# Splitting the low-part K subtraction between GpSimd and VectorE on every step, moving the Q projection to the other PSUM bank, and reordering TensorE work within a step

A Trainium2 kernel in raw Bass, reviewed for correctness before it was run.

## The reference

~~~python
import numpy as np
import jax
import jax.numpy as jnp
def _softmax(x, axis=-1):
    return jax.nn.softmax(x, axis=axis)
def _gelu(x):
    return jax.nn.gelu(x, approximate=True)
def _silu(x):
    return jax.nn.silu(x)
def _sigmoid(x):
    return jax.nn.sigmoid(x)
def _layernorm(x, axis=-1, eps=1e-05):
    m = jnp.mean(x, axis=axis, keepdims=True)
    v = jnp.var(x, axis=axis, keepdims=True)
    return (x - m) / jnp.sqrt(v + eps)
def _scatter_add(tgt, idx, src, axis=0):
    return tgt.at[idx].add(src)
def _segment_sum(src, seg, n):
    return jax.ops.segment_sum(src, seg, n)
kernel_name = 'mk_adj_resnorm_d1_adj_r2_9a4e15'
def setup_inputs(seed: int=0):
    np.random.seed(seed)
    _w = jnp.asarray
    def _rec_inputs():
        import jax
        import jax.numpy as jnp
        _gk = jax.random.key(seed)
        x = 7.22e-05 + 1 * jax.random.normal(jax.random.fold_in(_gk, 1), (128, 128, 512), jnp.float32)
        _a = jax.random.bernoulli(jax.random.fold_in(_gk, 2), 0.03125, (128, 128, 128))
        _a = jnp.logical_or(_a, jnp.eye(128, dtype=bool))
        adj = _a.astype(jnp.int32)
        return (x, adj)
    x, adj = _rec_inputs()
    def _L0_gnn_setup():
        import jax, jax.numpy as jnp
        import numpy as np
        import math
        D_MODEL = 512
        N_HEADS = 16
        D_HEAD = D_MODEL // N_HEADS
        B, S = (4, 1024)
        key = jax.random.key(seed)
        ks = jax.random.split(key, 10)
        x = jax.random.normal(ks[0], (B, S, D_MODEL), dtype=jnp.float32)
        mask = jax.random.randint(ks[1], (B, S, S), 0, 2, dtype=jnp.int32)
        eye = jnp.eye(S, dtype=jnp.int32)[None]
        mask = jnp.maximum(mask, eye)
        std = 1.0 / math.sqrt(D_MODEL)
        Wq = jax.random.normal(ks[2], (D_MODEL, D_MODEL), dtype=jnp.float32) * std
        Wk = jax.random.normal(ks[3], (D_MODEL, D_MODEL), dtype=jnp.float32) * std
        Wv = jax.random.normal(ks[4], (D_MODEL, D_MODEL), dtype=jnp.float32) * std
        Wo = jax.random.normal(ks[5], (D_MODEL, D_MODEL), dtype=jnp.float32) * std
        bq = jnp.zeros((D_MODEL,), dtype=jnp.float32)
        bk = jnp.zeros((D_MODEL,), dtype=jnp.float32)
        bv = jnp.zeros((D_MODEL,), dtype=jnp.float32)
        bo = jnp.zeros((D_MODEL,), dtype=jnp.float32)
        return {'x': x, 'mask': mask, 'Wq': Wq, 'bq': bq, 'Wk': Wk, 'bk': bk, 'Wv': Wv, 'bv': bv, 'Wo': Wo, 'bo': bo}
    _L0_gnn_all = _L0_gnn_setup()
    _L0_gnn_in = {k: v for k, v in _L0_gnn_all.items() if k in ('Wq', 'bq', 'Wk', 'bk', 'Wv', 'bv', 'Wo', 'bo')}
    del _L0_gnn_all
    return {'x': x, 'adj': adj, 'L0_gnn_Wq': _L0_gnn_in['Wq'], 'L0_gnn_bq': _L0_gnn_in['bq'], 'L0_gnn_Wk': _L0_gnn_in['Wk'], 'L0_gnn_bk': _L0_gnn_in['bk'], 'L0_gnn_Wv': _L0_gnn_in['Wv'], 'L0_gnn_bv': _L0_gnn_in['bv'], 'L0_gnn_Wo': _L0_gnn_in['Wo'], 'L0_gnn_bo': _L0_gnn_in['bo']}
def reference(x, adj, L0_gnn_Wq, L0_gnn_bq, L0_gnn_Wk, L0_gnn_bk, L0_gnn_Wv, L0_gnn_bv, L0_gnn_Wo, L0_gnn_bo):
    import jax
    import jax.numpy as jnp
    def _L0_gnn_ref(x, mask, Wq, bq, Wk, bk, Wv, bv, Wo, bo):
        import jax, jax.numpy as jnp
        import numpy as np
        import math
        D_MODEL = 512
        N_HEADS = 16
        D_HEAD = D_MODEL // N_HEADS
        B, S = (4, 1024)
        b, s, _ = x.shape
        scale = 1.0 / math.sqrt(D_HEAD)
        def heads(t):
            return t.reshape(b, s, N_HEADS, D_HEAD).transpose(0, 2, 1, 3)
        q = heads(x @ Wq + bq)
        k = heads(x @ Wk + bk)
        v = heads(x @ Wv + bv)
        scores = jnp.einsum('bhqd,bhkd->bhqk', q, k) * scale
        scores = jnp.where(mask[:, None] == 0, -jnp.inf, scores)
        attn = jax.nn.softmax(scores, axis=-1)
        out = jnp.einsum('bhqk,bhkd->bhqd', attn, v)
        out = out.transpose(0, 2, 1, 3).reshape(b, s, D_MODEL)
        return out @ Wo + bo
    x = _layernorm(x + _L0_gnn_ref(x, adj, L0_gnn_Wq, L0_gnn_bq, L0_gnn_Wk, L0_gnn_bk, L0_gnn_Wv, L0_gnn_bv, L0_gnn_Wo, L0_gnn_bo), axis=-1)
    return x
_drawn_inputs = setup_inputs
def setup_inputs(seed=0):
    import zlib
    import numpy as np
    out = dict(_drawn_inputs(seed))
    spreads = {'L0_gnn_bq': (0.0, 0.1),
     'L0_gnn_bk': (0.0, 0.1),
     'L0_gnn_bv': (0.0, 0.1),
     'L0_gnn_bo': (0.0, 0.1)}
    factors = {}
    for name, (base, spread) in spreads.items():
        noise = np.random.default_rng([zlib.crc32(name.encode()), seed]).standard_normal(out[name].shape)
        drawn = base * np.exp(spread * noise) if base else spread * noise
        out[name] = jnp.asarray(drawn.astype(out[name].dtype))
    for name, factor in factors.items():
        out[name] = (out[name] * factor).astype(out[name].dtype)
    return out
~~~

## The kernel before

This version passed the check below.

~~~python
from contextlib import ExitStack
import concourse.bass as bass
from concourse import mybir
ALU = mybir.AluOpType
ACT = mybir.ActivationFunctionType
F32 = mybir.dt.float32
F32R = mybir.dt.float32r
I32 = mybir.dt.int32
AX_X = mybir.AxisListType.X
P = 128
GB = 4
ROUND = 8
DH = 32
MASKED = -3.0e38
EPS = 1e-5
def gnn_attention(nc, x, adj, Wq, bq, Wk, bk, Wv, bv, Wo, bo, out):
    NB, S, D = x.shape
    KC = D // P
    H = D // DH
    HC = H // KC
    TOK = GB * S
    SCALE = float(DH) ** -0.5
    assert S == P and KC == GB == HC == 4 and NB % ROUND == 0
    FIRST, LAST = -ROUND, NB + 1
    BODY = 3
    ROUNDS = (NB - ROUND - BODY) // ROUND
    TAIL = BODY + ROUND * ROUNDS
    with ExitStack() as ctx:
        def sb(name, shape, dt=F32):
            return ctx.enter_context(nc.sbuf_tensor(name, shape, dt))
        def bank(name, shape):
            return ctx.enter_context(nc.psum_tensor(name, shape, F32))
        def sem(name):
            return ctx.enter_context(nc.semaphore(name))
        w_hi = [sb(f"w{w}_hi", [P, KC, D], F32R) for w in "kqvo"]
        w_lo = [sb(f"w{w}_lo", [P, KC, D], F32R) for w in "kqvo"]
        x_in = sb("x_in", [P, 2, TOK])
        xT_raw = sb("xT_raw", [P, TOK])
        xT_hi = [sb(f"xT_hi{i}", [P, KC, TOK], F32R) for i in range(2)]
        xT_lo = [sb(f"xT_lo{i}", [P, KC, TOK], F32R) for i in range(2)]
        qT = [sb(f"qT{i}", [P, KC, TOK]) for i in range(2)]
        q_hi = sb("q_hi", [P, KC, S], F32R)
        q_lo = sb("q_lo", [P, KC, S], F32R)
        k_blocks_hi = sb("k_blocks_hi", [P, KC, HC * S], F32R)
        k_blocks_lo = sb("k_blocks_lo", [P, KC, HC * S], F32R)
        kT = [sb(f"kT{i}", [P, KC, TOK]) for i in range(2)]
        v = sb("v", [P, ROUND, D])
        probs = [sb(f"probs{i}", [P, H, S]) for i in range(2)]
        probsT = sb("probsT", [P, 2 * HC, S])
        oT_hi = sb("oT_hi", [P, KC, S], F32R)
        oT_lo = sb("oT_lo", [P, KC, S], F32R)
        rows = sb("rows", [P, 2, D])
        adj_in = sb("adj_in", [P, 4, S], I32)
        mask_add = sb("mask_add", [P, 2, S])
        ident = sb("ident", [P, P])
        bq_col = sb("bq_col", [P, KC])
        bq_scaled = sb("bq_scaled", [P, KC])
        bk_col = sb("bk_col", [P, KC])
        bv_all = sb("bv_all", [P, D])
        bo_all = sb("bo_all", [P, D])
        neg_max = sb("neg_max", [P, 2, H])
        exp_sum = sb("exp_sum", [P, 2, H])
        inv_sum = sb("inv_sum", [P, 2, H])
        moments = sb("moments", [P, 2, 6])
        mean_var = sb("mean_var", [P, 2, 2])
        var_eps = sb("var_eps", [P, 2])
        rstd = sb("rstd", [P, 2])
        minus_half = sb("minus_half", [P, 1])
        eps = sb("eps", [P, 1])
        scores = bank("scores", [P, KC, HC * S])
        pT_bank = [bank(f"pT_bank{i}", [P, HC * S]) for i in range(2)]
        bank_a = bank("bank_a", [P, D])
        bank_b = bank("bank_b", [P, D])
        w_loaded = [[sem(f"w{w}_loaded{i}") for i in range(KC)] for w in "kqvo"]
        bqk_loaded, bv_loaded, bo_loaded = sem("bqk_loaded"), sem("bv_loaded"), sem("bo_loaded")
        x_loaded = [sem(f"x_loaded{i}") for i in range(2)]
        x_first_loaded = [sem(f"x_first_loaded{i}") for i in range(2)]
        adj_loaded = [sem(f"adj_loaded{i}") for i in range(4)]
        rows_loaded = [sem(f"rows_loaded{i}") for i in range(2)]
        rows_stored = [sem(f"rows_stored{i}") for i in range(2)]
        cleared = sem("cleared")
        ident_ready = sem("ident_ready")
        w_hi_ready, w_lo_ready = sem("w_hi_ready"), sem("w_lo_ready")
        bq_ready = sem("bq_ready")
        xT_done, xT_hi_ready, xT_lo_ready = sem("xT_done"), sem("xT_hi_ready"), sem("xT_lo_ready")
        q_done, q_ready = sem("q_done"), sem("q_ready")
        k_done, k_ready = sem("k_done"), sem("k_ready")
        v_done, v_ready = sem("v_done"), sem("v_ready")
        q_hi_ready, q_lo_ready, mask_ready = sem("q_hi_ready"), sem("q_lo_ready"), sem("mask_ready")
        o_hi_ready, o_lo_ready = sem("o_hi_ready"), sem("o_lo_ready")
        y_done, y_added, bo_added = sem("y_done"), sem("y_added"), sem("bo_added")
        moments_ready, mean_ready = sem("moments_ready"), sem("mean_ready")
        var_ready, rstd_ready, normed = sem("var_ready"), sem("rstd_ready"), sem("normed")
        k_hi_ready, k_lo_ready = sem("k_hi_ready"), sem("k_lo_ready")
        k_lo_ready_by_dve = sem("k_lo_ready_by_dve")
        scores_done, masked = sem("scores_done"), sem("masked")
        max_ready, exp_ready = sem("max_ready"), sem("exp_ready")
        inv_ready, probs_ready = sem("inv_ready"), sem("probs_ready")
        pT_done, pT_ready, o_done = sem("pT_done"), sem("pT_ready"), sem("o_done")
        def w_staged(w, c):
            return probs[w][:, HC * c:HC * (c + 1), :].rearrange("p h k -> p (h k)") if w < 2 else v[:, GB * (w - 2) + c, :]
        class Step:
            def __init__(self, n, u):
                self.n, self.u = n, u
                self.peeled = isinstance(n, int)
            def has(self, ahead):
                return not self.peeled or 0 <= ROUND * self.n + self.u + ahead < NB
            def no_projections_left(self):
                return self.peeled and ROUND * self.n + self.u + GB >= NB
            def slot(self, ahead, slots):
                return (self.u + ahead) % slots
            def group(self, ahead):
                return (self.u + ahead) // GB % 2
            def tokens(self, ahead):
                return slice((self.u + ahead) % GB * P, ((self.u + ahead) % GB + 1) * P)
            def fills(self, ahead, slots):
                return (ROUND // slots) * self.n + (self.u + ahead) // slots + 1
            def batch(self, ahead):
                return ROUND * self.n + (self.u + ahead)
        def wait(eng, semaphore, step, ahead, per=1, more=0):
            if step.peeled:
                upto = per * step.batch(ahead) + (more if per > 1 else 1)
                upto = min(upto, per * NB)
                if upto > 0:
                    eng.wait_ge(semaphore, upto)
            else:
                eng.wait_ge(semaphore, per * ROUND * step.n + (per * (step.u + ahead) + (more if per > 1 else 1)))
        def k_low_operands(st, j):
            rows_j, keys_j = slice(DH * j, DH * (j + 1)), slice(j * S, (j + 1) * S)
            return (k_blocks_lo[rows_j, :, keys_j], kT[st.group(1)][rows_j, :, st.tokens(1)],
                    k_blocks_hi[rows_j, :, keys_j].bitcast(F32))
        def v_bank(st):
            return bank_b if st.has(-1) else pT_bank[0]
        def run(eng, do_step):
            for s in range(FIRST, BODY):
                do_step(Step(s // ROUND, s % ROUND))
            with eng.Fori(0, ROUNDS) as n:
                for u in range(BODY, BODY + ROUND):
                    do_step(Step(n, u))
            for s in range(TAIL, LAST + 1):
                do_step(Step(s // ROUND, s % ROUND))
        block = ctx.enter_context(nc.Block())
        @block.sync
        def _(sp):
            def load_x(batch, c, dst, loaded):
                blocks = x[bass.ds(batch, GB)].rearrange("b (k t) (c q f) -> c q t (b k) f", t=DH, q=HC, f=DH)
                for q in range(HC):
                    sp.dma_start(dst[DH * q:DH * (q + 1), :].rearrange("t (b f) -> t b f", f=DH),
                                 blocks[c, q]).then_inc(loaded, 16)
            def load_weight(w, dram, chunks=range(KC)):
                for c in chunks:
                    sp.dma_start(w_staged(w, c), dram[c * P:(c + 1) * P, :]).then_inc(w_loaded[w][c], 16)
            for c in range(KC):
                load_x(0, c, x_in[:, c, :] if c < 2 else rows[:, c - 2, :],
                       x_loaded[c] if c < 2 else x_first_loaded[c - 2])
                load_weight(0, Wk, [c])
            sp.dma_start(bk_col[:], bk.rearrange("(c p) -> p c", p=P),
                         allow_slow_non_contiguous=True).then_inc(bqk_loaded, 16)
            sp.dma_start(bq_col[:], bq.rearrange("(c p) -> p c", p=P),
                         allow_slow_non_contiguous=True).then_inc(bqk_loaded, 16)
            load_weight(1, Wq)
            def step(st):
                u = st.u
                if st.has(-1):
                    slot = st.slot(-1, 2)
                    if st.peeled and st.batch(-1) < 2:
                        wait(sp, xT_done, st, 3)
                    else:
                        sp.wait_ge(rows_stored[slot], 16 * (st.fills(-1, 2) - 1))
                    sp.dma_start(rows[:, slot, :],
                                 x[bass.ds(st.batch(-1), 1)].rearrange("b t d -> t (b d)")
                                 ).then_inc(rows_loaded[slot], 16)
                c = (u + 2) % KC
                if st.has(10 - c) and not (st.peeled and st.batch(0) < FIRST + 2):
                    wait(sp, xT_done, st, 8)
                    load_x(st.batch(10 - c), c, x_in[:, c % 2, :], x_loaded[c % 2])
                if st.peeled and st.batch(0) == FIRST + 2:
                    load_weight(2, Wv)
                    sp.dma_start(bv_all[:], bv.partition_broadcast(P)).then_inc(bv_loaded, 16)
                if st.peeled and st.batch(0) == FIRST + 3:
                    load_weight(3, Wo)
                    sp.dma_start(bo_all[:], bo.partition_broadcast(P)).then_inc(bo_loaded, 16)
                if st.has(4):
                    slot = st.slot(4, 4)
                    wait(sp, mask_ready, st, 0)
                    sp.dma_start(adj_in[:, slot, :], adj[bass.ds(st.batch(4), 1)].rearrange("b q k -> q (b k)")
                                 ).then_inc(adj_loaded[slot], 16)
                if st.has(-2):
                    slot = st.slot(-2, 2)
                    wait(sp, normed, st, -2)
                    sp.dma_start(out[bass.ds(st.batch(-2), 1)].rearrange("b t d -> t (b d)"),
                                 rows[:, slot, :]).then_inc(rows_stored[slot], 16)
            run(sp, step)
            for slot in range(2):
                sp.wait_ge(rows_stored[slot], 16 * (NB // 2))
        @block.gpsimd
        def _(pool):
            nc.gpsimd.memset(ident[:], 0.0).then_inc(cleared, 1)
            nc.gpsimd.memset(minus_half[:], -0.5).then_inc(cleared, 1)
            nc.gpsimd.memset(eps[:], EPS).then_inc(cleared, 1)
            pool.wait_ge(cleared, 3)
            nc.gpsimd.affine_select(out=ident[:], in_=ident[:], compare_op=ALU.not_equal, fill=1.0, base=0,
                                    pattern=[[-1, P]], channel_multiplier=1).then_inc(ident_ready, 1)
            nc.gpsimd.memset(k_blocks_hi[:].bitcast(F32), 0.0).then_inc(cleared, 1)
            nc.gpsimd.memset(k_blocks_lo[:].bitcast(F32), 0.0).then_inc(cleared, 1)
            pool.wait_ge(cleared, 5)
            def k_low(st, heads, counts=1):
                for j in heads:
                    wait(pool, k_lo_ready, st, 1, per=4, more=counts * j)
                    wait(pool, k_hi_ready, st, 1, per=4, more=j + 1)
                    nc.gpsimd.tensor_tensor(*k_low_operands(st, j), ALU.subtract).then_inc(k_lo_ready, counts)
            def step(st):
                wait(pool, k_lo_ready, st, 0, per=4, more=4)
                if st.has(1):
                    pool.wait_ge(adj_loaded[st.slot(1, 4)], 16 * st.fills(1, 4))
                    wait(pool, masked, st, -1, per=4, more=4)
                if st.has(-2):
                    slot = st.slot(-2, 2)
                    if st.peeled and st.batch(-2) == 0:
                        pool.wait_ge(bo_loaded, 16)
                    pool.wait_ge(rows_loaded[slot], 16 * st.fills(-2, 2))
                    nc.gpsimd.tensor_tensor(rows[:, slot, :], rows[:, slot, :], bo_all[:],
                                            ALU.add).then_inc(bo_added, 1)
                if st.has(1):
                    nc.gpsimd.tensor_scalar(mask_add[:, st.slot(1, 2), :],
                                            adj_in[:, st.slot(1, 4), :],
                                            0.0, MASKED, ALU.is_equal, ALU.mult).then_inc(mask_ready, 1)
                if st.has(1):
                    wait(pool, mask_ready, st, 1)
                    wait(pool, bo_added, st, -2)
                    k_low(st, (0, 1), counts=2 if st.no_projections_left() else 1)
                if st.has(-2):
                    two = st.slot(-2, 2)
                    wait(pool, k_lo_ready, st, 1, per=4, more=4 if st.no_projections_left() else 2)
                    wait(pool, mean_ready, st, -2)
                    nc.gpsimd.tensor_tensor(var_eps[:, two:two + 1], mean_var[:, two, 1:2], eps[:],
                                            ALU.add).then_inc(var_ready, 1)
                    wait(pool, var_ready, st, -2)
                    nc.gpsimd.tensor_tensor(rstd[:, two:two + 1], var_eps[:, two:two + 1], minus_half[:],
                                            ALU.pow).then_inc(rstd_ready, 1)
                if st.has(1) and not st.no_projections_left():
                    wait(pool, rstd_ready, st, -2)
                    k_low(st, (2, 3))
            run(pool, step)
        @block.scalar
        def _(act):
            def weight_hi(w, chunks=range(KC)):
                for c in chunks:
                    act.wait_ge(w_loaded[w][c], 16)
                    nc.scalar.activation(w_hi[w][:, c, :], w_staged(w, c), ACT.Copy).then_inc(w_hi_ready, 1)
            def exps(st, ahead, c):
                two = st.slot(ahead, 2)
                wait(act, max_ready, st, ahead, per=4, more=c + 1)
                for h in range(HC * c, HC * (c + 1)):
                    last = nc.scalar.activation(probs[two][:, h, :], probs[two][:, h, :], ACT.Exp,
                                                bias=neg_max[:, two, h:h + 1],
                                                accum_out=exp_sum[:, two, h:h + 1])
                last.then_inc(exp_ready, 1)
            def k_high(st, heads):
                for j in heads:
                    rows_j = slice(DH * j, DH * (j + 1))
                    nc.scalar.activation(k_blocks_hi[rows_j, :, j * S:(j + 1) * S],
                                         kT[st.group(1)][rows_j, :, st.tokens(1)],
                                         ACT.Copy).then_inc(k_hi_ready, 1)
            def oT_high(st):
                wait(act, o_done, st, -2, per=4, more=4)
                nc.scalar.activation(oT_hi[:].rearrange("p c q -> p (c q)"), bank_a[:],
                                     ACT.Copy).then_inc(o_hi_ready, 1)
            def q_high(st):
                nc.scalar.activation(q_hi[:], qT[st.group(1)][:, :, st.tokens(1)],
                                     ACT.Copy).then_inc(q_hi_ready, 1)
            def probsT_out(st, c):
                wait(act, pT_done, st, -1, per=4, more=c + 1)
                if c >= 2:
                    wait(act, o_done, st, -1, per=4, more=c - 1)
                nc.scalar.activation(probsT[:, c % 2 * HC:(c % 2 + 1) * HC, :].rearrange("p h q -> p (h q)"),
                                     pT_bank[c % 2][:], ACT.Copy).then_inc(pT_ready, 1)
            def last_step(st):
                if st.has(-2):
                    oT_high(st)
                if st.has(-1):
                    probsT_out(st, 0)
                    probsT_out(st, 1)
                    exps(st, -1, 3)
                if st.has(1):
                    wait(act, scores_done, st, 0, per=4, more=4)
                    k_high(st, range(HC))
                    q_high(st)
                if st.has(0):
                    exps(st, 0, 0)
                if st.has(-1):
                    probsT_out(st, 2)
                    probsT_out(st, 3)
                if st.has(0):
                    exps(st, 0, 1)
                    exps(st, 0, 2)
            def step(st):
                if st.no_projections_left():
                    last_step(st)
                    return
                chunk = st.u % GB
                if st.has(-2):
                    oT_high(st)
                if st.has(-1):
                    exps(st, -1, 3)
                if st.has(8):
                    if chunk == 0:
                        wait(act, v_done, st, 3)
                    wait(act, xT_done, st, 8)
                    nc.scalar.activation(xT_hi[st.group(8)][:, chunk, :], xT_raw[:],
                                         ACT.Copy).then_inc(xT_hi_ready, 1)
                if st.peeled and st.batch(0) < -GB:
                    weight_hi(0, [chunk])
                if st.peeled and st.batch(0) == -GB - 1:
                    weight_hi(1)
                if st.peeled and st.batch(0) == -GB:
                    act.wait_ge(bqk_loaded, 32)
                    act.wait_ge(bq_ready, 1)
                if st.has(0):
                    exps(st, 0, 0)
                if st.has(4):
                    wait(act, k_done, st, 4)
                    nc.scalar.activation(kT[st.group(4)][:, chunk, :], bank_a[:], ACT.Identity,
                                         bias=bk_col[:, chunk:chunk + 1]).then_inc(k_ready, 1)
                if st.peeled and st.batch(0) == -GB:
                    weight_hi(2)
                if st.peeled and st.batch(0) == -GB + 1:
                    weight_hi(3)
                if st.has(1):
                    if st.peeled and st.batch(0) == -1:
                        act.wait_ge(cleared, 5)
                    wait(act, k_ready, st, 4)
                    wait(act, scores_done, st, 0, per=4, more=4)
                    k_high(st, (0, 1))
                if st.has(0):
                    exps(st, 0, 1)
                if st.has(1):
                    k_high(st, (2, 3))
                if st.has(-1):
                    probsT_out(st, 0)
                    probsT_out(st, 1)
                if st.has(4):
                    wait(act, q_done, st, 4)
                    nc.scalar.activation(qT[st.group(4)][:, chunk, :], bank_b[:], ACT.Identity,
                                         bias=bq_scaled[:, chunk:chunk + 1], scale=SCALE).then_inc(q_ready, 1)
                if st.has(1):
                    wait(act, q_ready, st, 4)
                    q_high(st)
                if st.has(-1):
                    probsT_out(st, 2)
                    probsT_out(st, 3)
                if st.has(0):
                    exps(st, 0, 2)
            run(act, step)
        @block.vector
        def _(dve):
            def weight_lo(w, chunks=range(KC)):
                for c in chunks:
                    dve.wait_ge(w_hi_ready, KC * w + c + 1)
                    nc.vector.tensor_tensor(w_lo[w][:, c, :], w_staged(w, c), w_hi[w][:, c, :].bitcast(F32),
                                            ALU.subtract).then_inc(w_lo_ready, 1)
            def masked_scores(st, c):
                two = st.slot(0, 2)
                wait(dve, scores_done, st, 0, per=4, more=c + 1)
                nc.vector.tensor_tensor(probs[two][:, HC * c:HC * (c + 1), :],
                                        scores[:, c, :].rearrange("p (j k) -> p j k", j=HC),
                                        mask_add[:, two, :].unsqueeze(1).broadcast_to([P, HC, S]),
                                        ALU.add).then_inc(masked, 1)
            def maxima(st, c):
                two = st.slot(0, 2)
                wait(dve, masked, st, 0, per=4, more=c + 1)
                nc.vector.tensor_reduce(neg_max[:, two, HC * c:HC * (c + 1)],
                                        probs[two][:, HC * c:HC * (c + 1), :], axis=AX_X, op=ALU.max,
                                        negate=True).then_inc(max_ready, 1)
            def normalise(st, ahead, c):
                two = st.slot(ahead, 2)
                heads = slice(HC * c, HC * (c + 1))
                wait(dve, exp_ready, st, ahead, per=4, more=c + 1)
                nc.vector.reciprocal(inv_sum[:, two, heads], exp_sum[:, two, heads]).then_inc(inv_ready, 1)
                wait(dve, inv_ready, st, ahead, per=4, more=c + 1)
                nc.vector.tensor_tensor(probs[two][:, heads, :], probs[two][:, heads, :],
                                        inv_sum[:, two, heads].unsqueeze(2).broadcast_to([P, HC, S]),
                                        ALU.mult).then_inc(probs_ready, 1)
            def oT_low(st):
                wait(dve, o_hi_ready, st, -2)
                nc.vector.tensor_tensor(oT_lo[:].rearrange("p c q -> p (c q)"), bank_a[:],
                                        oT_hi[:].bitcast(F32).rearrange("p c q -> p (c q)"),
                                        ALU.subtract).then_inc(o_lo_ready, 1)
            def x_transposed(st):
                chunk = st.u % GB
                src = x_in[:, chunk % 2, :]
                if st.peeled and st.batch(8) in (2, 3):
                    src = rows[:, chunk - 2, :]
                    dve.wait_ge(x_first_loaded[chunk - 2], 16 * HC)
                elif st.peeled and st.batch(8) < 2:
                    dve.wait_ge(x_loaded[chunk], 16 * HC)
                else:
                    dve.wait_ge(x_loaded[chunk % 2], 16 * HC * (st.fills(8, 2) - 1))
                wait(dve, xT_lo_ready, st, 7)
                nc.vector.transpose(xT_raw[:], src).then_inc(xT_done, 1)
            def y_and_moments(st):
                two = st.slot(-2, 2)
                wait(dve, y_done, st, -2)
                wait(dve, bo_added, st, -2)
                nc.vector.tensor_tensor(rows[:, two, :], bank_b[:], rows[:, two, :],
                                        ALU.add).then_inc(y_added, 1)
                wait(dve, y_added, st, -2)
                nc.vector.bn_stats(moments[:, two, :], rows[:, two, :]).then_inc(moments_ready, 1)
            def mean_and_variance(st):
                two = st.slot(-2, 2)
                nc.vector.bn_aggr(mean_var[:, two, :], moments[:, two, :]).then_inc(mean_ready, 1)
            def result(st):
                two = st.slot(-2, 2)
                wait(dve, rstd_ready, st, -2)
                nc.vector.tensor_scalar(rows[:, two, :], rows[:, two, :], mean_var[:, two, 0:1],
                                        rstd[:, two:two + 1], ALU.subtract, ALU.mult).then_inc(normed, 1)
            def q_low(st):
                wait(dve, q_hi_ready, st, 1)
                nc.vector.tensor_tensor(q_lo[:], qT[st.group(1)][:, :, st.tokens(1)], q_hi[:].bitcast(F32),
                                        ALU.subtract).then_inc(q_lo_ready, 1)
            def last_step(st):
                if st.has(-2):
                    oT_low(st)
                if st.has(-1):
                    normalise(st, -1, 2)
                if st.has(0):
                    wait(dve, mask_ready, st, 0)
                    masked_scores(st, 0)
                    masked_scores(st, 1)
                    maxima(st, 0)
                    maxima(st, 1)
                    masked_scores(st, 2)
                    masked_scores(st, 3)
                if st.has(-1):
                    normalise(st, -1, 3)
                if st.has(1):
                    for j in (2, 3):
                        wait(dve, k_hi_ready, st, 1, per=4, more=j + 1)
                        nc.vector.tensor_tensor(*k_low_operands(st, j), ALU.subtract).then_inc(k_lo_ready_by_dve, 1)
                    q_low(st)
                if st.has(0):
                    maxima(st, 2)
                if st.has(-2):
                    y_and_moments(st)
                    wait(dve, moments_ready, st, -2)
                if st.has(0):
                    maxima(st, 3)
                if st.has(-2):
                    mean_and_variance(st)
                if st.has(0):
                    normalise(st, 0, 0)
                if st.has(-2):
                    result(st)
                if st.has(0):
                    normalise(st, 0, 1)
            def step(st):
                if st.no_projections_left():
                    last_step(st)
                    return
                chunk = st.u % GB
                if st.has(-2):
                    oT_low(st)
                if st.has(8):
                    x_transposed(st)
                if st.has(0):
                    wait(dve, mask_ready, st, 0)
                    masked_scores(st, 0)
                    masked_scores(st, 1)
                    maxima(st, 0)
                    maxima(st, 1)
                    masked_scores(st, 2)
                    masked_scores(st, 3)
                if st.has(-1):
                    normalise(st, -1, 2)
                    normalise(st, -1, 3)
                if st.has(0):
                    maxima(st, 2)
                if st.has(-2):
                    y_and_moments(st)
                    wait(dve, moments_ready, st, -2)
                if st.has(0):
                    maxima(st, 3)
                if st.has(-2):
                    mean_and_variance(st)
                if st.has(8):
                    wait(dve, xT_hi_ready, st, 8)
                    nc.vector.tensor_tensor(xT_lo[st.group(8)][:, chunk, :], xT_raw[:],
                                            xT_hi[st.group(8)][:, chunk, :].bitcast(F32),
                                            ALU.subtract).then_inc(xT_lo_ready, 1)
                if st.peeled and st.batch(0) < -GB:
                    weight_lo(0, [chunk])
                if st.peeled and st.batch(0) == -GB - 1:
                    dve.wait_ge(bqk_loaded, 32)
                    nc.vector.tensor_scalar(bq_scaled[:], bq_col[:], SCALE, None, ALU.mult).then_inc(bq_ready, 1)
                    weight_lo(1)
                if st.peeled and st.batch(0) == -GB:
                    weight_lo(2)
                    dve.wait_ge(bv_loaded, 16)
                if st.peeled and st.batch(0) == -GB + 1:
                    weight_lo(3)
                if st.has(0):
                    normalise(st, 0, 0)
                    normalise(st, 0, 1)
                if st.has(-2):
                    result(st)
                if st.has(1):
                    q_low(st)
                if st.has(4):
                    wait(dve, v_done, st, 4)
                    nc.vector.tensor_tensor(v[:, st.slot(4, ROUND), :], v_bank(st)[:], bv_all[:],
                                            ALU.add).then_inc(v_ready, 1)
            run(dve, step)
        @block.tensor
        def _(pe):
            pe.wait_ge(ident_ready, 1)
            def three_passes(dst, left, right, first_use_of=None):
                for c in range(KC):
                    if first_use_of is not None:
                        pe.wait_ge(w_lo_ready, KC * first_use_of + c + 1)
                        pe.wait_ge(xT_lo_ready, c + 1)
                    for a, b in ((0, 0), (0, 1), (1, 0)):
                        last = nc.tensor.matmul(dst, left[a](c), right[b](c), start=(c == 0 and a == b),
                                                stop=(c == KC - 1 and a == 1))
                return last
            def scores_of(st, c):
                wait(pe, masked, st, -1, per=4, more=c + 1)
                nc.tensor.matmul(scores[:, c, :], q_hi[:, c, :], k_blocks_hi[:, c, :], start=True, stop=False)
                nc.tensor.matmul(scores[:, c, :], q_hi[:, c, :], k_blocks_lo[:, c, :], start=False, stop=False)
                nc.tensor.matmul(scores[:, c, :], q_lo[:, c, :], k_blocks_hi[:, c, :], start=False,
                                 stop=True).then_inc(scores_done, 1)
            def probs_transposed(st, c):
                two = st.slot(-1, 2)
                wait(pe, probs_ready, st, -1, per=4, more=c + 1)
                wait(pe, pT_ready, st, -1, per=4, more=c - 1)
                for j in range(HC):
                    last = nc.tensor.transpose(pT_bank[c % 2][:, j * S:(j + 1) * S],
                                               probs[two][:, HC * c + j, :], ident[:])
                last.then_inc(pT_done, 1)
            def attention_out(st, c):
                wait(pe, pT_ready, st, -1, per=4, more=c + 1)
                for j in range(HC):
                    h = HC * c + j
                    last = nc.tensor.matmul(bank_a[DH * j:DH * (j + 1), c * S:(c + 1) * S],
                                            v[:, st.slot(-1, ROUND), DH * h:DH * (h + 1)],
                                            probsT[:, c % 2 * HC + j, :], start=True, stop=True,
                                            tile_position=(0, DH * j))
                last.then_inc(o_done, 1)
            def scores_all(st):
                wait(pe, k_lo_ready, st, 0, per=4, more=4)
                if st.peeled and st.batch(0) > NB - GB:
                    pe.wait_ge(k_lo_ready_by_dve, 2 * (st.batch(0) - (NB - GB)))
                wait(pe, q_lo_ready, st, 0)
                for c in range(KC):
                    scores_of(st, c)
            def output_projection(st):
                if st.peeled and st.batch(-2) == 0:
                    pe.wait_ge(w_lo_ready, KC * 4)
                wait(pe, o_lo_ready, st, -2)
                wait(pe, v_ready, st, 3)
                wait(pe, y_added, st, -3)
                three_passes(bank_b[:], [lambda c: oT_hi[:, c, :], lambda c: oT_lo[:, c, :]],
                             [lambda c: w_hi[3][:, c, :], lambda c: w_lo[3][:, c, :]]).then_inc(y_done, 1)
            def last_step(st):
                if st.has(-1):
                    probs_transposed(st, 0)
                    probs_transposed(st, 1)
                if st.has(0):
                    scores_all(st)
                if st.has(-2):
                    output_projection(st)
                if st.has(-1):
                    wait(pe, k_ready, st, 4)
                    wait(pe, o_lo_ready, st, -2)
                    attention_out(st, 0)
                    attention_out(st, 1)
                    probs_transposed(st, 2)
                    probs_transposed(st, 3)
                    attention_out(st, 2)
                    attention_out(st, 3)
            def step(st):
                if st.no_projections_left():
                    last_step(st)
                    return
                chunk = st.u % GB
                cols = st.tokens(0)
                first = st.peeled and st.batch(4) == 0
                g = st.group(4)
                if st.has(0):
                    scores_all(st)
                if st.has(4):
                    if chunk == 0 and not first:
                        wait(pe, xT_lo_ready, st, 7)
                    if st.has(-2):
                        wait(pe, o_lo_ready, st, -2)
                    else:
                        wait(pe, k_ready, st, 3)
                    three_passes(bank_a[:], [lambda c: w_hi[0][:, c, cols], lambda c: w_lo[0][:, c, cols]],
                                 [lambda c: xT_hi[g][:, c, :], lambda c: xT_lo[g][:, c, :]],
                                 first_use_of=0 if first else None).then_inc(k_done, 1)
                if st.has(-2):
                    output_projection(st)
                if st.has(-1):
                    if st.peeled and st.batch(-1) == 0:
                        wait(pe, v_ready, st, 3)
                    probs_transposed(st, 0)
                    probs_transposed(st, 1)
                if st.has(4):
                    if st.has(-2):
                        wait(pe, y_added, st, -2)
                    else:
                        wait(pe, q_ready, st, 3)
                    three_passes(bank_b[:], [lambda c: w_hi[1][:, c, cols], lambda c: w_lo[1][:, c, cols]],
                                 [lambda c: xT_hi[g][:, c, :], lambda c: xT_lo[g][:, c, :]],
                                 first_use_of=1 if first else None).then_inc(q_done, 1)
                if st.has(-1):
                    wait(pe, k_ready, st, 4)
                    wait(pe, o_lo_ready, st, -2)
                    wait(pe, v_ready, st, -1)
                    attention_out(st, 0)
                    attention_out(st, 1)
                    probs_transposed(st, 2)
                    probs_transposed(st, 3)
                if st.has(4):
                    if st.has(-1):
                        wait(pe, q_ready, st, 4)
                    else:
                        wait(pe, v_ready, st, 3)
                    three_passes(v_bank(st)[:], [lambda c: xT_hi[g][:, c, cols], lambda c: xT_lo[g][:, c, cols]],
                                 [lambda c: w_hi[2][:, c, :], lambda c: w_lo[2][:, c, :]],
                                 first_use_of=2 if first else None).then_inc(v_done, 1)
                if st.has(-1):
                    attention_out(st, 2)
                    attention_out(st, 3)
            run(pe, step)
_INS = ['x', 'adj', 'L0_gnn_Wq', 'L0_gnn_bq', 'L0_gnn_Wk', 'L0_gnn_bk', 'L0_gnn_Wv', 'L0_gnn_bv',
        'L0_gnn_Wo', 'L0_gnn_bo']
def kernel(**inputs):
    import numpy as _np
    import concourse.bacc as _bacc
    from concourse import mybir as _mybir
    from concourse.bass_utils import run_bass_kernel_spmd as _run
    nc = _bacc.Bacc("TRN2", target_bir_lowering=False, num_devices=1)
    arrays, args = {}, []
    for name in _INS:
        a = _np.ascontiguousarray(inputs[name])
        arrays[f"in_{name}_dram"] = a
        args.append(nc.dram_tensor(f"in_{name}_dram", a.shape, _mybir.dt.from_np(a.dtype), kind="ExternalInput").ap())
    shape = arrays["in_x_dram"].shape
    args.append(nc.dram_tensor("out_dram", shape, _mybir.dt.float32, kind="ExternalOutput").ap())
    gnn_attention(nc, *args)
    r = _run(nc, [arrays], core_ids=[0])
    return r.results[0]["out_dram"]
~~~

## The change

The low halves of the block-diagonal K operand are now made by GpSimd (heads 0 and 1 of each chunk) and VectorE (heads 2 and 3) on every step, not only in the final steps. Each engine signals on its own semaphore. The steady-state Q projection moves to `bank_a`, between the K projection and the attention output, so it no longer waits for the residual add that frees `bank_b`. The third and fourth probability transposes now precede the first attention matmuls, which gives TensorE work while ScalarE evacuates Q.

~~~diff
--- before.py
+++ after.py
@@ -90,10 +90,10 @@
         o_hi_ready, o_lo_ready = sem("o_hi_ready"), sem("o_lo_ready")
         y_done, y_added, bo_added = sem("y_done"), sem("y_added"), sem("bo_added")
         moments_ready, mean_ready = sem("moments_ready"), sem("mean_ready")
         var_ready, rstd_ready, normed = sem("var_ready"), sem("rstd_ready"), sem("normed")
-        k_hi_ready, k_lo_ready = sem("k_hi_ready"), sem("k_lo_ready")
-        k_lo_ready_by_dve = sem("k_lo_ready_by_dve")
+        k_lo01_ready, k_lo23_ready = sem("k_lo01_ready"), sem("k_lo23_ready")
+        k_hi_ready = sem("k_hi_ready")
         scores_done, masked = sem("scores_done"), sem("masked")
         max_ready, exp_ready = sem("max_ready"), sem("exp_ready")
         inv_ready, probs_ready = sem("inv_ready"), sem("probs_ready")
         pT_done, pT_ready, o_done = sem("pT_done"), sem("pT_ready"), sem("o_done")
@@ -128,8 +128,10 @@
         def k_low_operands(st, j):
             rows_j, keys_j = slice(DH * j, DH * (j + 1)), slice(j * S, (j + 1) * S)
             return (k_blocks_lo[rows_j, :, keys_j], kT[st.group(1)][rows_j, :, st.tokens(1)],
                     k_blocks_hi[rows_j, :, keys_j].bitcast(F32))
+        def q_bank(st):
+            return bank_a if st.has(-1) else bank_b
         def v_bank(st):
             return bank_b if st.has(-1) else pT_bank[0]
         def run(eng, do_step):
             for s in range(FIRST, BODY):
@@ -203,15 +205,10 @@
                                     pattern=[[-1, P]], channel_multiplier=1).then_inc(ident_ready, 1)
             nc.gpsimd.memset(k_blocks_hi[:].bitcast(F32), 0.0).then_inc(cleared, 1)
             nc.gpsimd.memset(k_blocks_lo[:].bitcast(F32), 0.0).then_inc(cleared, 1)
             pool.wait_ge(cleared, 5)
-            def k_low(st, heads, counts=1):
-                for j in heads:
-                    wait(pool, k_lo_ready, st, 1, per=4, more=counts * j)
-                    wait(pool, k_hi_ready, st, 1, per=4, more=j + 1)
-                    nc.gpsimd.tensor_tensor(*k_low_operands(st, j), ALU.subtract).then_inc(k_lo_ready, counts)
             def step(st):
-                wait(pool, k_lo_ready, st, 0, per=4, more=4)
+                wait(pool, k_lo01_ready, st, 0, per=2, more=2)
                 if st.has(1):
                     pool.wait_ge(adj_loaded[st.slot(1, 4)], 16 * st.fills(1, 4))
                     wait(pool, masked, st, -1, per=4, more=4)
                 if st.has(-2):
@@ -227,21 +224,21 @@
                                             0.0, MASKED, ALU.is_equal, ALU.mult).then_inc(mask_ready, 1)
                 if st.has(1):
                     wait(pool, mask_ready, st, 1)
                     wait(pool, bo_added, st, -2)
-                    k_low(st, (0, 1), counts=2 if st.no_projections_left() else 1)
+                    for j in (0, 1):
+                        wait(pool, k_lo01_ready, st, 1, per=2, more=j)
+                        wait(pool, k_hi_ready, st, 1, per=4, more=j + 1)
+                        nc.gpsimd.tensor_tensor(*k_low_operands(st, j), ALU.subtract).then_inc(k_lo01_ready, 1)
                 if st.has(-2):
                     two = st.slot(-2, 2)
-                    wait(pool, k_lo_ready, st, 1, per=4, more=4 if st.no_projections_left() else 2)
+                    wait(pool, k_lo01_ready, st, 1, per=2, more=2)
                     wait(pool, mean_ready, st, -2)
                     nc.gpsimd.tensor_tensor(var_eps[:, two:two + 1], mean_var[:, two, 1:2], eps[:],
                                             ALU.add).then_inc(var_ready, 1)
                     wait(pool, var_ready, st, -2)
                     nc.gpsimd.tensor_tensor(rstd[:, two:two + 1], var_eps[:, two:two + 1], minus_half[:],
                                             ALU.pow).then_inc(rstd_ready, 1)
-                if st.has(1) and not st.no_projections_left():
-                    wait(pool, rstd_ready, st, -2)
-                    k_low(st, (2, 3))
             run(pool, step)
         @block.scalar
         def _(act):
             def weight_hi(w, chunks=range(KC)):
@@ -340,9 +337,9 @@
                     probsT_out(st, 0)
                     probsT_out(st, 1)
                 if st.has(4):
                     wait(act, q_done, st, 4)
-                    nc.scalar.activation(qT[st.group(4)][:, chunk, :], bank_b[:], ACT.Identity,
+                    nc.scalar.activation(qT[st.group(4)][:, chunk, :], q_bank(st)[:], ACT.Identity,
                                          bias=bq_scaled[:, chunk:chunk + 1], scale=SCALE).then_inc(q_ready, 1)
                 if st.has(1):
                     wait(act, q_ready, st, 4)
                     q_high(st)
@@ -413,8 +410,12 @@
                 two = st.slot(-2, 2)
                 wait(dve, rstd_ready, st, -2)
                 nc.vector.tensor_scalar(rows[:, two, :], rows[:, two, :], mean_var[:, two, 0:1],
                                         rstd[:, two:two + 1], ALU.subtract, ALU.mult).then_inc(normed, 1)
+            def k_low(st):
+                for j in (2, 3):
+                    wait(dve, k_hi_ready, st, 1, per=4, more=j + 1)
+                    nc.vector.tensor_tensor(*k_low_operands(st, j), ALU.subtract).then_inc(k_lo23_ready, 1)
             def q_low(st):
                 wait(dve, q_hi_ready, st, 1)
                 nc.vector.tensor_tensor(q_lo[:], qT[st.group(1)][:, :, st.tokens(1)], q_hi[:].bitcast(F32),
                                         ALU.subtract).then_inc(q_lo_ready, 1)
@@ -433,11 +434,9 @@
                     masked_scores(st, 3)
                 if st.has(-1):
                     normalise(st, -1, 3)
                 if st.has(1):
-                    for j in (2, 3):
-                        wait(dve, k_hi_ready, st, 1, per=4, more=j + 1)
-                        nc.vector.tensor_tensor(*k_low_operands(st, j), ALU.subtract).then_inc(k_lo_ready_by_dve, 1)
+                    k_low(st)
                     q_low(st)
                 if st.has(0):
                     maxima(st, 2)
                 if st.has(-2):
@@ -486,8 +485,10 @@
                     wait(dve, xT_hi_ready, st, 8)
                     nc.vector.tensor_tensor(xT_lo[st.group(8)][:, chunk, :], xT_raw[:],
                                             xT_hi[st.group(8)][:, chunk, :].bitcast(F32),
                                             ALU.subtract).then_inc(xT_lo_ready, 1)
+                if st.has(1):
+                    k_low(st)
                 if st.peeled and st.batch(0) < -GB:
                     weight_lo(0, [chunk])
                 if st.peeled and st.batch(0) == -GB - 1:
                     dve.wait_ge(bqk_loaded, 32)
@@ -545,11 +546,10 @@
                                             probsT[:, c % 2 * HC + j, :], start=True, stop=True,
                                             tile_position=(0, DH * j))
                 last.then_inc(o_done, 1)
             def scores_all(st):
-                wait(pe, k_lo_ready, st, 0, per=4, more=4)
-                if st.peeled and st.batch(0) > NB - GB:
-                    pe.wait_ge(k_lo_ready_by_dve, 2 * (st.batch(0) - (NB - GB)))
+                wait(pe, k_lo01_ready, st, 0, per=2, more=2)
+                wait(pe, k_lo23_ready, st, 0, per=2, more=2)
                 wait(pe, q_lo_ready, st, 0)
                 for c in range(KC):
                     scores_of(st, c)
             def output_projection(st):
@@ -604,26 +604,27 @@
                         wait(pe, v_ready, st, 3)
                     probs_transposed(st, 0)
                     probs_transposed(st, 1)
                 if st.has(4):
-                    if st.has(-2):
-                        wait(pe, y_added, st, -2)
+                    if st.has(-1):
+                        wait(pe, k_ready, st, 4)
                     else:
                         wait(pe, q_ready, st, 3)
-                    three_passes(bank_b[:], [lambda c: w_hi[1][:, c, cols], lambda c: w_lo[1][:, c, cols]],
+                    three_passes(q_bank(st)[:], [lambda c: w_hi[1][:, c, cols], lambda c: w_lo[1][:, c, cols]],
                                  [lambda c: xT_hi[g][:, c, :], lambda c: xT_lo[g][:, c, :]],
                                  first_use_of=1 if first else None).then_inc(q_done, 1)
                 if st.has(-1):
-                    wait(pe, k_ready, st, 4)
-                    wait(pe, o_lo_ready, st, -2)
+                    probs_transposed(st, 2)
+                    probs_transposed(st, 3)
+                    wait(pe, q_ready, st, 4)
                     wait(pe, v_ready, st, -1)
                     attention_out(st, 0)
                     attention_out(st, 1)
-                    probs_transposed(st, 2)
-                    probs_transposed(st, 3)
                 if st.has(4):
-                    if st.has(-1):
-                        wait(pe, q_ready, st, 4)
+                    if st.has(-2):
+                        wait(pe, y_added, st, -2)
+                    elif st.has(-1):
+                        wait(pe, q_ready, st, 3)
                     else:
                         wait(pe, v_ready, st, 3)
                     three_passes(v_bank(st)[:], [lambda c: xT_hi[g][:, c, cols], lambda c: xT_lo[g][:, c, cols]],
                                  [lambda c: w_hi[2][:, c, :], lambda c: w_lo[2][:, c, :]],
~~~

## The check

The check is the build for the chip, then a run in the instruction-level simulator with its race detector on. The run must end, and the outputs must be finite and agree with the reference within bounds. The ways it can end:

A. it passes
B. a data race: two accesses to the same memory (SBUF, PSUM or DRAM) that nothing orders, a PSUM bank conflict among them
C. a semaphore race: a wait that different increments can meet, or an increment or clear that is not ordered with a wait and can change what the wait sees
D. deadlock or hang: instructions wait on each other for ever, whether the build finds the cycle, the simulator stops, or the run times out
E. NaN or inf turns up in an output or on the way
F. wrong values: finite, but they differ from the reference by more than the check allows
G. a read of memory that was never written or still holds another tile's data, or an access out of bounds
H. the build refuses the kernel: no space, an operand or instruction that the hardware rules do not allow, or a check of the builder such as low-precision accumulation
I. the chip stops the program with an error

## The review, before the run

Below, b is the step's batch. Steps run from -8 to 129, the loop covers 3 to 114, and `last_step` takes over at 124.

**`bank_a`, the riskiest area.** For b ≥ 2 the order is K, Q, attention output, evacuation.
- K waits for `o_lo_ready` at -2. VectorE's read follows `o_hi_ready`, so both readers of the old attention output are finished.
- Q waits with `wait(pe, k_ready, st, 4)`, so ScalarE has read K.
- `attention_out(0)` follows `wait(pe, q_ready, st, 4)`, so ScalarE has read Q.
- The dropped `o_lo_ready` wait before attention is covered by the one before K.

**`bank_b`.** The output projection waits for `v_ready` at 3 and `y_added` at -3. V waits for `y_added` at -2. VectorE reads V before the next output projection.

**Start-up change of banks.** For b ≤ 0, Q is in `bank_b` and V is in `pT_bank[0]`.
- At b = 1, `q_bank` gives `bank_a` and `v_bank` gives `bank_b`. K waits for `k_ready` at 3, which is enough because step 0 put only K there.
- V at b = 1 takes `elif st.has(-1)`, whose `q_ready` at 3 is batch 4, the last Q held in `bank_b`.
- The transposes into `pT_bank[0]` at b = 1 still wait for step 0's `v_ready`.
- ScalarE uses the same `q_bank(st)`, so producer and consumer agree.

**`k_blocks_lo`.** GpSimd writes rows 0–63, VectorE writes rows 64–127, and TensorE reads all of them.
- RAW: `scores_all` waits for 2b+2 on both `k_lo01_ready` and `k_lo23_ready`. Each gains two per batch over 128 batches, 256 in all. The peeled cap is 2·128 = 256. In the loop the value is 16n+2u+2, which is the same number.
- WAR: both writers wait for `k_hi_ready`, which ScalarE raises only after `scores_done` reaches 4b+4. VectorE has also waited for that in `masked_scores(st, 3)`.
- Zero fill: VectorE's first write, at b = -1, follows `k_hi_ready`. ScalarE raises that after `act.wait_ge(cleared, 5)`, so the memset is ordered transitively.

**`k_blocks_hi` and `kT` overwrites.** ScalarE's next `k_high` waits for scores, and scores waited for both low-part semaphores. The `kT` buffer rewritten at step 4g was last read at step 4g-2. `k_done` at 4g comes after scores of batch 4g, which waited for low parts made at 4g-1.

**Transposes moved forward.** `probs_transposed(2)` and `(3)` wait for `pT_ready` counts 1 and 2, so each bank is empty. `probsT_out(2)` and `(3)` wait for `o_done` counts 1 and 2 before overwriting `probsT`.

**Deadlock trace of one steady step.**
- VectorE's new `k_low` needs ScalarE's `k_high(2, 3)`. That needs K, the scores and the maxima for chunks 0 and 1, all earlier on their engines.
- ScalarE evacuates transposes 0 and 1 before Q, and TensorE issues them before Q.
- `probs_transposed(2)` and `(3)` need VectorE's `normalise(st, -1, 2)` and `(st, -1, 3)`, which precede `k_low`.
- V needs `y_added`, also before `k_low`. GpSimd's `rstd` needs `mean_ready`, likewise before it.
- No cycle appears. Step 123 into 124 is also sound; `last_step` keeps its TensorE order.

**Removed GpSimd wait on `rstd_ready`.** The next `rstd` write waits for `mean_ready`, which VectorE raises after the preceding step's `result` waited for `rstd_ready`. The old final steps relied on the same order.

**Semaphores.** Each changed semaphore has one incrementing engine. GpSimd waits for its own count before each further increment of `k_lo01_ready`.

**Operands and numerics.** Heads 2 and 3 use partitions 64–95 and 96–127. Both inputs and the output share a quadrant, and the old `last_step` already ran this instruction. The arithmetic is unchanged; Q's first matmul has `start=True`. SBUF, PSUM and semaphore totals are unchanged.

Least trust: the `bank_a`/`bank_b` hand-over at b = 0, 1 and 2, where the guarding conditions change from step to step. Each case closes.

A 91%, B 3%, C 1%, D 3%, E 0.3%, F 0.8%, G 0.3%, H 0.5%, I 0.1%

Forecast: A.

## The result

The version passed the check.

## Which parts matter

Each of these was run through the same check:

- the change without its part at lines 608 to 625 (from `if st.has(-2):`) of the kernel before: failed with a data race ("PsumBankConflict: PSUM bank conflict (core 0): PE WRITE(bank_a) and the earlier Activation READ(bank_a) both use PSUM bank 6, partitions 0-31, and nothing orders them: the earlier instruction is Activation instruction #78 and engine PE is only synchronized with Activation instructions through #76. Two engines may not access one 2048-byte PSUM bank within the same 32-partition quadrant at the same time, reads included and whether or not their bytes overlap (here partitions 0-127 on Activation and 0-31 on PE): the bank is one single-ported RAM per partitio")

## Why

The run with a part left out decides the riskiest place, the move of Q into `bank_a`. In that version TensorE keeps its old step order: Q goes to `bank_b`, and the `q_ready` wait for the current step stands only before V. ScalarE already reads `q_bank(st)[:]`. The check reports "PE WRITE(bank_a) and the earlier Activation READ(bank_a)" with nothing ordering them.

The instruction numbers can be counted, taking `nc.scalar.activation` calls from one.
- Steps b = -8 to -5 give 2, 2, 2 and 6. Steps -4 to 0 give 7, 7, 3, 8 and 20. That is 57 before b = 1.
- At b = 1 come four exps (61), the xT copy (62), four exps (66), K (67), two `k_high` (69), four exps (73) and two `k_high` (75). Then come `probsT_out(st, 0)` (76), `probsT_out(st, 1)` (77) and the Q evacuation (78).

So #78 is Q's read of `bank_a` at b = 1. The limit #76 is what `attention_out(st, 0)` gets from `wait(pe, pT_ready, st, -1, per=4, more=c + 1)`. The write on partitions 0-31 fits its first head, `bank_a[DH * j:DH * (j + 1), ...]` with j = 0. The old `k_ready` wait reaches only #67.

The full change closes this on both sides.
- TensorE writes `three_passes(q_bank(st)[:], ...)` after `wait(pe, k_ready, st, 4)`, so K has been read before Q overwrites it.
- `wait(pe, q_ready, st, 4)` now stands before `attention_out(st, 0)`, so Q has been read before attention overwrites it.
- From b = 2 the next K waits for `o_lo_ready` at -2, which follows both reads of the attention output. That also covers the attention wait that was removed.

`bank_b` loses Q when `st.has(-1)` becomes true, so V's guard changes there. At b = 1, `elif st.has(-1)` waits for `q_ready` at 3, which is batch 4, the last Q in `bank_b`. The `wait(pe, q_ready, st, 4)` before attention, already passed by then, covers that count too. From b = 2, `y_added` at -2 says that the output projection has been read. Using `y_added` at b = 1 would give a target of zero and so no wait at all, and the order would rest on that earlier `q_ready` wait (not run).

The low half of K rests on two counts. GpSimd adds two per batch to `k_lo01_ready` and VectorE two to `k_lo23_ready`. `scores_all` waits for both with `per=2, more=2`, that is 2b + 2, capped at 256. The loop gives 16n + 2u + 2, the same number. Without the `k_lo01_ready` wait, GpSimd's rows of `k_blocks_lo` would be unordered at the first scores, at b = 0. VectorE's rows are also written before `q_lo_ready` is raised, since `q_low` follows `k_low` on that engine (neither was run).

Overwriting `k_blocks_lo` is safe because both writers wait for `k_hi_ready`. ScalarE raises it only after `scores_done` reaches 4b + 4. The zero fill is ordered through `act.wait_ge(cleared, 5)` at b = -1.

The earlier transposes do not deadlock. On VectorE, `normalise(st, -1, 2)` and `normalise(st, -1, 3)` stand before the new `k_low(st)`. On ScalarE, `probsT_out(st, 0)` and `probsT_out(st, 1)` stand before the Q evacuation. TensorE waits for those before it waits for `q_ready`.

The evidence does not settle which single line of the left-out part is needed, since that part holds the Q bank, the order and several waits together. That version also has ScalarE read a bank where TensorE did not put Q, so its values would presumably be wrong too (the run reports the conflict, not values). The K split and the early transposes are backed by the pass and the code; no run removes the K split, and the early transposes were removed only together with the rest of that part.

## On a chip

The pass does not show that the new order is faster on a chip; no timing is shown. The Trainium skill's SBUF page says that a VectorE instruction with two SBUF inputs contends with a GpSimd instruction that reads SBUF, so the two halves of the K subtraction may block each other there, which costs time rather than correctness.

## The review in hindsight

The forecast was right. The deciding step was "`attention_out(0)` follows `wait(pe, q_ready, st, 4)`, so ScalarE has read Q", beside the check that ScalarE and TensorE use the same `q_bank(st)`. Those two are among the things the left-out part undoes, and that run failed on `bank_a`.

The review also put its least trust in "the `bank_a`/`bank_b` hand-over at b = 0, 1 and 2". The count of activations puts the reported conflict at b = 1, inside that window.

One small gap remains. The `bank_a` order is stated "For b ≥ 2", and the start-up paragraph covers K, V and the transposes at b = 1 but never says what orders attention after Q there. The answer is that the `q_ready` wait sits under `if st.has(-1):`, which already holds at b = 1. Likewise, the remark that the dropped `o_lo_ready` wait is covered applies only from b = 2; at b = 1 there is no earlier attention output to protect.

## What to carry to other kernels

When a result moves to another PSUM bank, move three things together: the producer's destination, the consumer's source, and the wait that says the consumer has finished, which must stand before the next writer of the new bank. Check also that the producer waits until the new bank's earlier contents have been read, and that the old bank's remaining writers are still guarded. Check the first step on which the bank choice changes by itself; the run with TensorE's part left out failed exactly there. The Trainium skill's PSUM page counts reads as well as writes in one bank and quadrant as collisions, so a wait on an earlier instruction of the reading engine is not enough.
